# A change to a kernel

A Trainium2 kernel in raw Bass. Each change is traced through the code before it is run; then its result is given, and at the end why.

## The inputs

From the reference program:

~~~python
kernel_name = 'mk_dlrm_tower_d1_rec_r8_8ade28'
~~~

The reference program's inputs, by name, type and shape:

~~~text
r_dense_x: float32 [2048, 128]
ids: int32 [2048, 26]
tbl_0: float32 [1000, 128]
tbl_1: float32 [1000, 128]
tbl_2: float32 [1250, 128]
tbl_3: float32 [12500, 128]
tbl_4: float32 [1000, 128]
tbl_5: float32 [12500, 128]
tbl_6: float32 [125000, 128]
tbl_7: float32 [12500, 128]
tbl_8: float32 [1000, 128]
tbl_9: float32 [1000, 128]
tbl_10: float32 [12500, 128]
tbl_11: float32 [12500, 128]
tbl_12: float32 [1250, 128]
tbl_13: float32 [1000, 128]
tbl_14: float32 [1250, 128]
tbl_15: float32 [1250, 128]
tbl_16: float32 [1250, 128]
tbl_17: float32 [1000, 128]
tbl_18: float32 [1250, 128]
tbl_19: float32 [12500, 128]
tbl_20: float32 [1250, 128]
tbl_21: float32 [1000, 128]
tbl_22: float32 [1250, 128]
tbl_23: float32 [1000, 128]
tbl_24: float32 [12500, 128]
tbl_25: float32 [1250, 128]
W_top1: float32 [479, 512]
b_top1: float32 [512]
W_top2: float32 [512, 256]
b_top2: float32 [256]
W_top3: float32 [256, 1]
~~~

## The kernel

This version passes the check below. Lines that stand in the diff are not repeated here, as marked.

~~~python
from contextlib import ExitStack
import numpy as np
import concourse.bass as bass
from concourse import mybir
F32 = mybir.dt.float32
F32R = mybir.dt.float32r
F16 = mybir.dt.float16
I32 = mybir.dt.int32
ALU = mybir.AluOpType
ACT = mybir.ActivationFunctionType
P = 128
BATCH = 2048
DIM = 128
TABLES = 26
NF = TABLES + 1
TILES = BATCH // P
LAST = TILES - 1
HID1, HID2 = 512, 256
ONE_HOT = [0, 1, 4, 8, 9, 13, 17, 21, 23]
ONE_HOT_ROWS = 1000
GATHERED = [f for f in range(TABLES) if f not in ONE_HOT]
FEATURES = ONE_HOT + GATHERED + [TABLES]
NO = len(ONE_HOT)
# ... lines 24 to 41 stand in the diff
G_PER_UNIT = GROUPS // G_UNITS
BATCHES = [(t, 2) for t in range(0, TILES - 2, 2)] + [(TILES - 2, 1), (TILES - 1, 1)]
NB = len(BATCHES)
PAIRED = TILES // 2 - 1
NK = (NF - 1) // 2
ZCOLS = NF - 1
LAST_PAIRS = (NF - 1) * ZCOLS + NK
IROWS = 9
PCHUNK = IROWS * NK
PCHUNKS = NF // IROWS
N1, N2 = HID1 // P, HID2 // P
PIECES = N1 + N2 + 1
ACCS = 2
DENSE_BUFS = 3
Y_BUFS = 4
def batch_of(t):
    return t // 2 if t < LAST else NB - 1
def gathered_from(t):
    return 0 if t in (0, LAST) else NO
# ... lines 61 to 70 stand in the diff
    if t == LAST - 1:
        return [(PAIRED - 2, PIECES - 1)] if g == 0 else []
    pieces = []
    for b in range(PAIRED - 1):
        for at, j in (((2, 2), 0), ((2, 3), 1), ((3, 0), 2), ((3, 1), 3), ((3, 2), 4), ((3, 3), 5), ((4, 0), 6)):
            if (t, g) == (2 * b + at[0], at[1]):
                pieces.append((b, j))
    return pieces
UNITS = [("T", 0, u) for u in range(len(t_units(0)))]
for _t in range(TILES):
    UNITS += [("G", _t, 0), ("G", _t, 1)]
    if _t < LAST:
        UNITS += [("T", _t + 1, 0)]
    UNITS += [("G", _t, 2), ("G", _t, 3)]
    if _t < LAST:
        UNITS += [("T", _t + 1, u) for u in range(1, len(t_units(_t + 1)))]
UNIT_NO = {u: n for n, u in enumerate(UNITS)}
def act_reads(n):
    kind, _, u = UNITS[n]
    return kind == "G" or u % 2 == 0
def dve_reads(n):
    kind, _, u = UNITS[n]
    return kind == "G" or u % 2 == 1
def act_read_count(n):
    return sum(act_reads(m) for m in range(n + 1))
# ... lines 96 to 104 stand in the diff
def pair_rows():
    rows = []
    for i in range(NF):
        for k in range(1, NK + 1):
            place = NF * i + k if i < NF - 1 else LAST_PAIRS + k - 1
            a, b = sorted((FEATURES[place // ZCOLS], FEATURES[place % ZCOLS]))
            rows.append(a * (NF - 1) - a * (a - 1) // 2 + b - a - 1)
    return np.array(rows + list(range(len(rows), len(rows) + DIM)))
def dlrm(nc, dense_cols, ids, ids_rows, tables, w1, b1, w2, b2, w3, out):
    with ExitStack() as ctx:
        def sb(name, shape, dt=F32):
            return ctx.enter_context(nc.sbuf_tensor(name, shape, dt))
        def ps(name, shape):
            return ctx.enter_context(nc.psum_tensor(name, shape, F32))
        def sem(name):
# ... lines 120 to 127 stand in the diff
        dense_t = sb("dense_t", [P, DENSE_BUFS, BLOCK])
        h1 = sb("h1", [P, N1, BLOCK])
        h2 = sb("h2", [P, N2, BLOCK])
        w1_sb = sb("w1_sb", [P, PCHUNKS + 1, HID1])
        w2_sb = sb("w2_sb", [P, N1, HID2])
# ... lines 133 to 162 stand in the diff
        hi_made = sem("hi_made")
        lo_made = sem("lo_made")
        cleared = sem("cleared")
        consts_made = sem("consts_made")
        row_no_made = sem("row_no_made")
        weights_loaded = sem("weights_loaded")
        ids_spread = sem("ids_spread")
        ids_spread_act = sem("ids_spread_act")
        one_hot_made = sem("one_hot_made")
        one_hot_made_act = sem("one_hot_made_act")
        distance_made = sem("distance_made")
        minus_row_made = sem("minus_row_made")
        one_hot_used = sem("one_hot_used")
        table_read = sem("table_read")
        placed = sem("placed")
        ring_filled = sem("ring_filled")
        ring_read_act = sem("ring_read_act")
        ring_read_dve = sem("ring_read_dve")
        z_stored = [sem(f"z_stored{h}") for h in range(2)]
        pairs_loaded = [sem(f"pairs_loaded{h}") for h in range(2)]
        mlp_filled = sem("mlp_filled")
        mlp_read = sem("mlp_read")
        y_stored = [sem(f"y_stored{r}") for r in range(Y_BUFS)]
        block = ctx.enter_context(nc.Block())
        def load_table(eng, k):
# ... lines 188 to 194 stand in the diff
            first, n = t_units(t)[u]
            src = ring[UNIT_NO["T", t, u] % 2][:].rearrange("p b n -> p (b n)")[:, 0:n * P]
            return ct_features(t, first, n), src.rearrange("p (k s g) -> p k s g", k=n, s=SBLK)
# ... lines 198 to 204 stand in the diff
            at = gu * G_PER_UNIT + 4 * b
            return z[0:GCOLS, t % 2, :, at:at + 4].rearrange("p c g -> p g c")
# ... lines 207 to 216 stand in the diff
            t, n = BATCHES[b]
            return dense_t[:, t // 2 % DENSE_BUFS, t % 2 * P:(t % 2 + n) * P].rearrange(
                "p (t s g) -> p s t g", t=n, s=SBLK)
        @block.sync
        def _(sp):
            def store_z(t):
                b = batch_of(t)
                last = UNIT_NO["G", t, G_UNITS - 1]
                sp.wait_ge(ring_read_act, act_read_count(last))
                sp.wait_ge(ring_read_dve, dve_read_count(last))
                at = (t - BATCHES[b][0]) * GROUPS
                for s in range(SBLK):
                    sp.dma_start(z_dram[b][:, :, s, at:at + GROUPS],
                                 z[s * NF:(s + 1) * NF, t % 2, s * NF:s * NF + ZCOLS, :]).then_inc(z_stored[t % 2], 16)
            def load_pairs(b):
                t, n = BATCHES[b]
                if b >= 2:
                    sp.wait_ge(mlp_filled, PIECES * (b - 2) + N1)
                for tile in range(t, t + n):
                    sp.wait_ge(z_stored[tile % 2], 16 * SBLK * (tile // 2 + 1))
                cols = n * P
                start = z_dram[b][0, 0, 0, 0:1].offset
                for c in range(PCHUNKS):
                    m = min(IROWS, NF - 1 - c * IROWS)
                    src = bass.AP(z_dram[b].tensor, start + (NF * c * IROWS + 1) * cols,
                                  [[NF * cols, m], [cols, NK], [1, cols]])
                    sp.dma_start(pairs[0:m * NK, b % 2, c, 0:cols], src).then_inc(pairs_loaded[b % 2], 16)
                src = bass.AP(z_dram[b].tensor, start + LAST_PAIRS * cols, [[cols, NK], [1, cols]])
                sp.dma_start(pairs[PCHUNK - NK:PCHUNK, b % 2, PCHUNKS - 1, 0:cols], src).then_inc(
                    pairs_loaded[b % 2], 16)
            def store_y(b):
                t, n = BATCHES[b]
                sp.wait_ge(mlp_read, PIECES * (b + 1))
                dst = out[t * P:(t + n) * P, :].rearrange("(t s g) o -> o s t g", t=n, s=SBLK)
                sp.dma_start(dst, y[:, b % Y_BUFS, 0:n * P].rearrange("o (s t g) -> o s t g", s=SBLK, t=n)).then_inc(
                    y_stored[b % Y_BUFS], 16)
            sp.dma_start(idx[:, 0, :], ids[:, 0, :]).then_inc(idx_loaded[0], 16)
            sp.dma_start(ids_int, ids_rows).then_inc(ids_loaded, 16)
            for k in range(NO):
                if k >= RAW_BUFS:
                    sp.wait_ge(lo_made, k - RAW_BUFS + 1)
                load_table(sp, k)
                if k == 1:
                    sp.dma_start(idx[:, 1:TILES, :], ids[:, 1:TILES, :]).then_inc(idx_loaded[1], 16)
                if k == 4:
                    for r in range(DENSE_BUFS):
                        sp.dma_start(dense_t[:, r, :], dense_cols[:, r * BLOCK:(r + 1) * BLOCK]).then_inc(
                            dense_loaded[r], 16)
            for dst, src in (
                (w1_sb[0:PCHUNK, 0:PCHUNKS, :], w1[0:PCHUNK * PCHUNKS, :].rearrange("(c p) n -> p c n", p=PCHUNK)),
                (w1_sb[:, PCHUNKS, :], w1[PCHUNK * PCHUNKS:PCHUNK * PCHUNKS + DIM, :]),
                (w2_sb[:], w2.rearrange("(c p) n -> p c n", p=P)),
                (w3_sb[:], w3),
                (b1_sb[:], b1),
                (b2_sb[:], b2),
            ):
                sp.dma_start(dst, src).then_inc(weights_loaded, 16)
            for b, (t, n) in enumerate(BATCHES):
                for tile in range(t, t + n):
                    store_z(tile)
                load_pairs(b)
                if 1 <= b < PAIRED:
                    store_y(b - 1)
            for b in range(PAIRED - 1, NB):
                store_y(b)
            for r in range(Y_BUFS):
                sp.wait_ge(y_stored[r], 16 * len(range(r, NB, Y_BUFS)))
        @block.gpsimd
        def _(pool):
            pool.memset(ident[:], 0.0).then_inc(cleared, 1)
            pool.memset(pick[:], 0.0).then_inc(cleared, 1)
            pool.iota(row_no_i[:], [[1, CHUNKS]], base=0, channel_multiplier=CHUNKS).then_inc(consts_made, 1)
            pool.wait_ge(cleared, 2)
            pool.affine_select(out=ident[:], in_=ident[:], compare_op=ALU.not_equal, fill=1.0, base=0,
                               pattern=[[-1, P]], channel_multiplier=1).then_inc(consts_made, 1)
            pool.affine_select(out=pick[:], in_=pick[:], compare_op=ALU.not_equal, fill=1.0, base=0,
                               pattern=[[-1, NO], [0, P]], channel_multiplier=1).then_inc(consts_made, 1)
            for t in range(TILES):
# ... lines 295 to 304 stand in the diff
                        table = FEATURES[f]
# ... lines 306 to 352 stand in the diff
                        pe.wait_ge(ring_read_act, act_read_count(n - 2))
                    if dve_reads(n - 2):
                        pe.wait_ge(ring_read_dve, dve_read_count(n - 2))
# ... lines 356 to 362 stand in the diff
                                      gathered_rows(t, first + i), ident[:])
                mm.then_inc(ring_filled, 1)
            def products(t, gu):
                n = UNIT_NO["G", t, gu]
                if gu == 0:
                    pe.wait_ge(placed, t + 1)
                    last = UNIT_NO["T", t, len(t_units(t)) - 1]
                    pe.wait_ge(ring_read_act, act_read_count(last))
                    pe.wait_ge(ring_read_dve, dve_read_count(last))
                ring_free(n)
                for i in range(G_PER_UNIT):
                    g = gu * G_PER_UNIT + i
                    four = ct[:, t % 2, g].rearrange("p s f -> p (s f)")
                    mm = pe.matmul(ring[n % 2][0:GCOLS, i // 4, (i % 4) * GCOLS:(i % 4 + 1) * GCOLS], four, four,
                                   start=True, stop=True)
                mm.then_inc(ring_filled, 1)
            def mlp_piece(b, j):
                done = PIECES * b + j
                cols = BATCHES[b][1] * P
                if j == 0:
                    pe.wait_ge(pairs_loaded[b % 2], 16 * (PCHUNKS + 1) * (b // 2 + 1))
                    if b == 0:
                        pe.wait_ge(weights_loaded, 16 * 6)
                if done >= ACCS:
                    pe.wait_ge(mlp_read, done - ACCS + 1)
                if j < N1:
                    m = slice(j * P, (j + 1) * P)
                    for c in range(PCHUNKS):
                        pe.matmul(acc(b, j), w1_sb[0:PCHUNK, c, m], pairs[:, b % 2, c, 0:cols],
                                  start=(c == 0), stop=False)
                    mm = pe.matmul(acc(b, j), w1_sb[:, PCHUNKS, m], dense_view(b), start=False, stop=True)
                elif j < N1 + N2:
                    m = slice((j - N1) * P, (j - N1 + 1) * P)
                    for c in range(N1):
                        if j == N1:
                            pe.wait_ge(mlp_read, PIECES * b + c + 1)
                        mm = pe.matmul(acc(b, j), w2_sb[:, c, m], h1[:, c, 0:cols], start=(c == 0), stop=(c == N1 - 1))
                else:
                    for c in range(N2):
                        pe.wait_ge(mlp_read, PIECES * b + N1 + c + 1)
                        mm = pe.matmul(acc(b, j)[0:1, :], w3_sb[:, c:c + 1], h2[:, c, 0:cols],
                                       start=(c == 0), stop=(c == N2 - 1))
                mm.then_inc(mlp_filled, 1)
            def fill(t, g):
                for b, j in gap_pieces(t, g):
# ... lines 408 to 426 stand in the diff
                    products(t, g)
                    if g == 3 and t < LAST - 1:
                        transposes(t + 1, 1)
                        transposes(t + 1, 2)
                    for q in gap_lookups(t, g):
                        look_up(q)
                    if g == 1 and t < LAST:
                        transposes(t + 1, 0)
                    fill(t, g)
                    if g == 3 and t == LAST - 1:
                        transposes(LAST, 1)
                        for j in range(N1 - 1):
                            mlp_piece(PAIRED - 1, j)
                        transposes(LAST, 2)
                        transposes(LAST, 3)
                        mlp_piece(PAIRED - 1, N1 - 1)
            for j in range(N1, PIECES):
                mlp_piece(PAIRED - 1, j)
            for b in range(PAIRED, NB):
                for j in range(PIECES):
                    mlp_piece(b, j)
        @block.scalar
# ... lines 449 to 467 stand in the diff
            def read_products(t, gu):
                act.wait_ge(ring_filled, UNIT_NO["G", t, gu] + 1)
# ... lines 470 to 478 stand in the diff
                act.wait_ge(dense_loaded[t // 2 % DENSE_BUFS], 16 * (t // 2 // DENSE_BUFS + 1))
                at = t % 2 * P
                return act.copy(ct_features(t, NF - 1, 1)[:, 0],
                                dense_t[:, t // 2 % DENSE_BUFS, at:at + P].rearrange("p (s g) -> p s g", s=SBLK))
            def read_piece(b, j):
                cols = BATCHES[b][1] * P
                act.wait_ge(mlp_filled, PIECES * b + j + 1)
                if j < N1:
                    act.activation(h1[:, j, 0:cols], acc(b, j), ACT.Relu, bias=b1_sb[:, j:j + 1]).then_inc(mlp_read, 1)
                elif j < N1 + N2:
                    act.activation(h2[:, j - N1, 0:cols], acc(b, j), ACT.Relu, bias=b2_sb[:, j - N1:j - N1 + 1]).then_inc(
                        mlp_read, 1)
                else:
                    if b >= Y_BUFS:
                        act.wait_ge(y_stored[b % Y_BUFS], 16 * (b // Y_BUFS))
                    act.copy(y[:, b % Y_BUFS, 0:cols], acc(b, j)[0:1, :]).then_inc(mlp_read, 1)
                if j == N1 - 1 and b + DENSE_BUFS < TILES // 2:
                    r = b % DENSE_BUFS
                    at = (b + DENSE_BUFS) * BLOCK
                    act.dma_start(dense_t[:, r, :], dense_cols[:, at:at + BLOCK]).then_inc(dense_loaded[r], 16)
            def fill(t, g):
                for b, j in gap_pieces(t, g):
# ... lines 501 to 538 stand in the diff
                        read_table(q)
                    if g == 1 and t < LAST:
                        read_transposed(nxt, 0)
                    fill(t, g)
                    if g == 3 and t == LAST - 1:
                        for j in range(N1 - 1):
                            read_piece(PAIRED - 1, j)
                        read_transposed(nxt, 2)
                        read_piece(PAIRED - 1, N1 - 1)
                    if g == 1 and t < LAST:
                        mm = place_dense(nxt)
                        for k in range(early):
                            mm = place_table(nxt, k)
                        if early == tables_of:
                            mm.then_inc(placed, 1)
                    if g == 2 and t < LAST and early < tables_of:
                        for k in range(early, NO):
                            mm = place_table(nxt, k)
                        mm.then_inc(placed, 1)
            for j in range(N1, PIECES):
                read_piece(PAIRED - 1, j)
            for b in range(PAIRED, NB):
                for j in range(PIECES):
                    read_piece(b, j)
        @block.vector
        def _(dve):
            def compare(q, c):
# ... lines 566 to 582 stand in the diff
                dve.wait_ge(ring_filled, UNIT_NO["G", t, gu] + 1)
                z_free(dve, t, gu)
                dve.tensor_copy(z_view(t, gu, 1), gram_view(t, gu, 1)).then_inc(ring_read_dve, 1)
            def read_transposed(t, u):
                dve.wait_ge(ring_filled, UNIT_NO["T", t, u] + 1)
                dve.tensor_copy(*transposed_unit(t, u)).then_inc(ring_read_dve, 1)
            dve.wait_ge(consts_made, 3)
            dve.tensor_copy(row_no[:], row_no_i[:]).then_inc(row_no_made, 1)
            dve.memset(one[:], 1.0).then_inc(row_no_made, 1)
# ... lines 592 to 614 stand in the diff
    from concourse.bass_utils import run_bass_kernel_spmd
    nc = bacc.Bacc("TRN2", target_bir_lowering=False, num_devices=1, dynamic_dma_scratch_size=4096)
    ids = np.asarray(inputs["ids"])
    arrays = {name: np.asarray(inputs[name]) for name in
              ["W_top2"] + [f"tbl_{f}" for f in range(TABLES)]}
    arrays["ids"] = ids.reshape(TILES, P, TABLES).transpose(1, 0, 2)
    arrays["ids_rows"] = ids.T[ONE_HOT]
    arrays["dense_cols"] = np.asarray(inputs["r_dense_x"]).T
    arrays["W_top1"] = np.asarray(inputs["W_top1"])[pair_rows()]
    for name in ("b_top1", "b_top2", "W_top3"):
        arrays[name] = np.asarray(inputs[name]).reshape(-1, P).T
    feed, aps = {}, {}
    for name, a in arrays.items():
        a = np.ascontiguousarray(a)
        feed[f"in_{name}"] = a
        aps[name] = nc.dram_tensor(f"in_{name}", a.shape, mybir.dt.from_np(a.dtype), kind="ExternalInput").ap()
    out = nc.dram_tensor("out", (BATCH, 1), F32, kind="ExternalOutput").ap()
    dlrm(nc, aps["dense_cols"], aps["ids"], aps["ids_rows"], [aps[f"tbl_{f}"] for f in range(TABLES)],
         aps["W_top1"], aps["b_top1"], aps["W_top2"], aps["b_top2"], aps["W_top3"], out)
    return run_bass_kernel_spmd(nc, [feed], core_ids=[0]).results[0]["out"]
~~~

## The check

Each version is built for the chip and then run in the instruction-level simulator with its race detector on. The run must end, and the outputs must be finite and agree with the reference within bounds. A version can fail by a data race, a semaphore race, a deadlock, NaN or inf, wrong values, a read of memory that it has not written, or a refusal by the build. The simulator fills memory that was never written with NaN and refuses most reads of bytes that still belong to an earlier tile. The race detector takes semaphore waits and drains, with what follows from them, as order. Queue order serves between TensorE's matmuls and transposes, except in the row-tile case below; on another engine it does not order a compute instruction's write after an earlier compute instruction's read, whatever the distance. It also counts as data races, when nothing orders them, two engines on one PSUM bank and 32-partition quadrant, reads included; two matmuls from different row tiles of one tiling mode into one bank and quadrant; and two Pool instructions in which different Q7 cores both read or both write the same 16 partitions, the cores being counted from each operand's start partition. A wait on an engine's compute instruction covers its earlier compute instructions. Most reads of SBUF or PSUM bytes last written under another tensor's name are refused, padding included.

## Change 1, to the kernel above

~~~diff
--- before.py
+++ after.py
@@ -24,18 +24,22 @@
 NG = len(GATHERED)
 CHUNKS = 8
 CROWS = ONE_HOT_ROWS // CHUNKS
-OH_BUFS = 10
+OH_BUFS = 7
 RAW_BUFS = 6
 WIDE = CROWS // 16 * 16
 ACT_CHUNKS = [3, 7]
 BLOCK = 2 * P
-LOOKUPS = (TILES // 2 - 1) * NO
-HEAD_LOOKUPS = 8
+LTILES = 3
+WIDTH = LTILES * P
+BLOCKS = -(-(TILES - 2) // LTILES)
+LOOKUPS = BLOCKS * NO
+HEAD_LOOKUPS = 7
 GAPS = 4
 SBLK = 4
 GROUPS = P // SBLK
 GCOLS = SBLK * NF
-ROW_BUFS = 3
+TILE_SEMS = 3
+ROWS = 41
 T_UNIT = 8
 NT = 4
 G_UNITS = 4
@@ -61,10 +65,21 @@
 def t_units(t):
     return [(a, min(T_UNIT, TABLES - a)) for a in range(gathered_from(t), TABLES, T_UNIT)]
 def gathered_count(t, u):
-    return 16 * sum(t_units(v)[u][1] for v in range(t % ROW_BUFS, t + 1, ROW_BUFS) if u < len(t_units(v)))
+    return 16 * sum(t_units(v)[u][1] for v in range(t % TILE_SEMS, t + 1, TILE_SEMS) if u < len(t_units(v)))
+def columns_of(q):
+    first = 1 + q // NO * LTILES
+    return first * P, min(first + LTILES, LAST) * P
+def row_users(t, first, n):
+    units = []
+    for f in range(max(first, NO), first + n):
+        old = t * NG + f - NO - ROWS
+        if old >= 0:
+            units.append(("T", old // NG, (NO + old % NG - gathered_from(old // NG)) // T_UNIT))
+    return units
 def lookups_until(n):
-    gaps = GAPS * (LAST - 3) + 3
-    return min(LOOKUPS, HEAD_LOOKUPS + -(-n * (LOOKUPS - HEAD_LOOKUPS) // gaps))
+    if n <= GAPS - 1:
+        return min(NO, HEAD_LOOKUPS + n)
+    return min(LOOKUPS, NO + -(-(n - GAPS + 1) * NO // (GAPS * LTILES)))
 def gap_lookups(t, g):
     return range(lookups_until(GAPS * t + g), lookups_until(GAPS * t + g + 1))
 def gap_pieces(t, g):
@@ -96,9 +111,9 @@
 def dve_read_count(n):
     return sum(dve_reads(m) for m in range(n + 1))
 def by_act(q, c):
-    return q < HEAD_LOOKUPS and c in ACT_CHUNKS
+    return q < NO and c in ACT_CHUNKS
 def act_made_count(q, c):
-    return sum(by_act(a, d) for a in range(min(q, HEAD_LOOKUPS)) for d in range(CHUNKS)) + sum(
+    return sum(by_act(a, d) for a in range(min(q, NO)) for d in range(CHUNKS)) + sum(
         by_act(q, d) for d in range(c + 1))
 def dve_made_count(q, c):
     return CHUNKS * q + c + 1 - act_made_count(q, c)
@@ -120,8 +135,8 @@
             return ctx.enter_context(nc.semaphore(name))
         tab_hi = sb("tab_hi", [P, NO, CHUNKS, DIM], F32R)
         tab_lo = sb("tab_lo", [P, NO, CHUNKS, DIM], F32R)
-        looked_up = sb("looked_up", [P, 2, NO, BLOCK])
-        rows = sb("rows", [P, ROW_BUFS, NG, DIM])
+        looked_up = sb("looked_up", [P, 2, NO, WIDTH])
+        rows = sb("rows", [P, ROWS, DIM])
         ct = sb("ct", [P, 2, GROUPS, SBLK, NF])
         z = sb("z", [P, 2, GCOLS, GROUPS])
         pairs = sb("pairs", [PCHUNK, 2, PCHUNKS, BLOCK])
@@ -133,30 +148,30 @@
         w3_sb = sb("w3_sb", [P, N2])
         b1_sb = sb("b1_sb", [P, N1])
         b2_sb = sb("b2_sb", [P, N2])
-        one_hot = sb("one_hot", [CROWS, OH_BUFS, BLOCK], F32R)
+        one_hot = sb("one_hot", [CROWS, OH_BUFS, WIDTH], F32R)
         small = sb("small", [33, BATCH // 2])
         ids16 = small[0:NO, :].bitcast(F16)
         y = small[32:33, :].rearrange("o (r n) -> o r n", r=Y_BUFS)
         one = sb("one", [P, 1])
         minus_row = sb("minus_row", [P, CHUNKS])
-        distance = sb("distance", [CROWS, BLOCK])
         pick = sb("pick", [NO, NO, P], F16)
         row_no_i = sb("row_no_i", [P, CHUNKS], I32)
         row_no = sb("row_no", [P, CHUNKS])
         ident = sb("ident", [P, P])
         idx = sb("idx", [P, TILES, TABLES], I32)
-        raw = z[:].rearrange("p h c g -> p (h c g)")[:, 0:RAW_BUFS * CHUNKS * DIM].rearrange(
-            "p (r n) -> p r n", r=RAW_BUFS)
+        distance = h1[0:CROWS].rearrange("p c n -> p (c n)")[:, 0:WIDTH]
+        raw = [z[:, int(r < 3)].rearrange("p c g -> p (c g)")[:, r % 3 * CHUNKS * DIM:(r % 3 + 1) * CHUNKS * DIM]
+               for r in range(RAW_BUFS)]
         ids_int = ct[0:NO, 1].rearrange("p g s f -> p (g s f)")[:, 0:BATCH].bitcast(I32)
         ring = [ps(f"ring{r}", [P, 2, 512]) for r in range(2)]
-        spread_ids = ps("spread_ids", [P, 2, BLOCK])
-        table_out = ps("table_out", [P, 2, BLOCK])
+        spread_ids = ps("spread_ids", [P, 512])
+        table_out = ps("table_out", [P, 512])
         mlp = [ps(f"mlp{r}", [P, 2, BLOCK]) for r in range(2)]
         z_dram = [nc.dram_tensor(f"z_dram{b}", [NF, ZCOLS, SBLK, n * GROUPS], F32, kind="Internal").ap()
                   for b, (_, n) in enumerate(BATCHES)]
         idx_loaded = [sem(f"idx_loaded{i}") for i in range(2)]
         dense_loaded = [sem(f"dense_loaded{r}") for r in range(DENSE_BUFS)]
-        gathered = [[sem(f"gathered{r}_{u}") for u in range(NT)] for r in range(ROW_BUFS)]
+        gathered = [[sem(f"gathered{r}_{u}") for u in range(NT)] for r in range(TILE_SEMS)]
         ids_loaded = sem("ids_loaded")
         ids_converted = sem("ids_converted")
         raw_loaded = [sem(f"raw_loaded{r}") for r in range(RAW_BUFS)]
@@ -188,7 +203,7 @@
             src = tables[ONE_HOT[k]].rearrange("(p c) d -> p (c d)", c=CHUNKS)
             r = k % RAW_BUFS
             for a, b in ((0, WIDE), (WIDE, CROWS)):
-                eng.dma_start(raw[a:b, r, :], src[a:b, :]).then_inc(raw_loaded[r], 16)
+                eng.dma_start(raw[r][a:b, :], src[a:b, :]).then_inc(raw_loaded[r], 16)
         def ct_features(t, first, n):
             return ct[:, t % 2].rearrange("p g s f -> p f s g")[:, first:first + n]
         def transposed_unit(t, u):
@@ -198,7 +213,7 @@
         def gathered_rows(t, f):
             if f < NO:
                 return looked_up[:, 1].rearrange("p k n -> p (k n)")[:, f * DIM:(f + 1) * DIM]
-            return rows[:, t % ROW_BUFS, f - NO, :]
+            return rows[:, (t * NG + f - NO) % ROWS, :]
         def gram_view(t, gu, b):
             return ring[UNIT_NO["G", t, gu] % 2][0:GCOLS, b, 0:4 * GCOLS].rearrange("p (g c) -> p g c", g=4)
         def z_view(t, gu, b):
@@ -207,10 +222,19 @@
         def z_free(eng, t, gu):
             if gu == 0 and t >= 2:
                 eng.wait_ge(z_stored[t % 2], 16 * SBLK * (t // 2))
-        def ids_bank(q):
-            return ring[1][:, 0, :].rearrange("p (r n) -> p r n", r=2) if q in (2, 3) else spread_ids[:]
+        def ids_of(q):
+            a, b = columns_of(q)
+            return spread_ids[:, 0:b - a]
+        def ids_for_act(q):
+            a, b = columns_of(q)
+            return mlp[1][:].rearrange("p r n -> p (r n)")[:, 0:b - a]
+        def hot(q, c):
+            a, b = columns_of(q)
+            return one_hot[:, (q * CHUNKS + c) % OH_BUFS, 0:b - a]
         def table_bank(q):
-            return (mlp[0] if q < HEAD_LOOKUPS and q % 2 else table_out)[:, 0, :]
+            a, b = columns_of(q)
+            bank = mlp[0][:].rearrange("p r n -> p (r n)") if q < NO and q % 2 else table_out
+            return bank[:, 0:b - a]
         def acc(b, j):
             return mlp[(PIECES * b + j) % ACCS][:, 0, 0:BATCHES[b][1] * P]
         def dense_view(b):
@@ -295,10 +319,9 @@
                 if t < 2:
                     pool.wait_ge(idx_loaded[t], 16)
                 for u, (first, n) in enumerate(t_units(t)):
-                    if t >= ROW_BUFS:
-                        old = min(max(0, first + n - 1 - gathered_from(t - ROW_BUFS)) // T_UNIT,
-                                  len(t_units(t - ROW_BUFS)) - 1)
-                        pool.wait_ge(ring_filled, UNIT_NO["T", t - ROW_BUFS, old] + 1)
+                    users = row_users(t, first, n)
+                    if users:
+                        pool.wait_ge(ring_filled, max(UNIT_NO[user] for user in users) + 1)
                     if t == LAST and u == 0:
                         pool.wait_ge(placed, LAST - 2)
                     for f in range(first, first + n):
@@ -306,47 +329,42 @@
                         pool.indirect_dma_start(
                             gathered_rows(t, f), None, tables[table],
                             bass.IndirectOffsetOnAxis(ap=idx[:, t, table:table + 1], axis=0)).then_inc(
-                                gathered[t % ROW_BUFS][u], 16)
+                                gathered[t % TILE_SEMS][u], 16)
         @block.tensor
         def _(pe):
-            def spread_pair(bank, p):
-                for q in range(2 * p, min(2 * p + 2, LOOKUPS)):
-                    at = q // NO * BLOCK + P
-                    mm = pe.matmul(bank[:, q % 2, :], pick[:, q % NO, :], ids16[:, at:at + BLOCK],
-                                   start=True, stop=True)
-                return mm
-            def spread(p):
-                if p >= 2:
-                    pe.wait_ge(one_hot_made, dve_made_count(1 if p == 2 else 2 * p - 1, CHUNKS - 1))
-                if 2 * p < LOOKUPS:
-                    spread_pair(ids_bank(2 * p), p).then_inc(ids_spread, 1)
-            def spread_act(p):
-                if p:
-                    pe.wait_ge(one_hot_made_act, act_made_count(2 * p - 1, CHUNKS - 1))
-                spread_pair(mlp[1], p).then_inc(ids_spread_act, 1)
+            def spread(q):
+                if q == LOOKUPS:
+                    return
+                if q:
+                    pe.wait_ge(one_hot_made, dve_made_count(q - 1, CHUNKS - 1))
+                if q == NO:
+                    pe.wait_ge(ids_converted, 2)
+                a, b = columns_of(q)
+                pe.matmul(ids_of(q), pick[:, q % NO, :], ids16[:, a:b], start=True, stop=True).then_inc(ids_spread, 1)
+            def spread_act(q):
+                if q:
+                    pe.wait_ge(one_hot_made_act, act_made_count(q - 1, CHUNKS - 1))
+                a, b = columns_of(q)
+                pe.matmul(ids_for_act(q), pick[:, q % NO, :], ids16[:, a:b], start=True, stop=True).then_inc(
+                    ids_spread_act, 1)
             def look_up(q):
                 k = q % NO
                 if q < NO:
                     pe.wait_ge(lo_made, q + 1)
-                if q > HEAD_LOOKUPS and q % 2:
-                    spread((q + 1) // 2)
                 for c in range(CHUNKS):
                     if by_act(q, c):
                         pe.wait_ge(one_hot_made_act, act_made_count(q, c))
                     else:
                         pe.wait_ge(one_hot_made, dve_made_count(q, c))
-                    if 3 < q < HEAD_LOOKUPS and q % 2 and c == CHUNKS - 2:
-                        spread((q + 1) // 2)
+                    if c == (ACT_CHUNKS[-1] - 1 if q < NO else CHUNKS - 1):
+                        spread(q + 1)
+                    if q < NO - 1 and c == ACT_CHUNKS[-1]:
+                        spread_act(q + 1)
                     if c == 0 and q >= 2:
-                        pe.wait_ge(table_read, q - 1 if q < HEAD_LOOKUPS else q)
-                    hot = one_hot[:, (q * CHUNKS + c) % OH_BUFS, :]
-                    pe.matmul(table_bank(q), tab_hi[0:CROWS, k, c, :], hot, start=(c == 0), stop=False)
-                    pe.matmul(table_bank(q), tab_lo[0:CROWS, k, c, :], hot, start=False,
+                        pe.wait_ge(table_read, q - 1 if q < NO else q)
+                    pe.matmul(table_bank(q), tab_hi[0:CROWS, k, c, :], hot(q, c), start=(c == 0), stop=False)
+                    pe.matmul(table_bank(q), tab_lo[0:CROWS, k, c, :], hot(q, c), start=False,
                               stop=(c == CHUNKS - 1)).then_inc(one_hot_used, 1)
-                if q == 1:
-                    spread(2)
-                if q < HEAD_LOOKUPS - 1 and q % 2:
-                    spread_act((q + 1) // 2)
             def ring_free(n):
                 if n >= 2:
                     if act_reads(n - 2):
@@ -356,7 +374,7 @@
             def transposes(t, u):
                 first, count = t_units(t)[u]
                 n = UNIT_NO["T", t, u]
-                pe.wait_ge(gathered[t % ROW_BUFS][u], gathered_count(t, u))
+                pe.wait_ge(gathered[t % TILE_SEMS][u], gathered_count(t, u))
                 ring_free(n)
                 for i in range(count):
                     mm = pe.transpose(ring[n % 2][:, i // 4, (i % 4) * P:(i % 4 + 1) * P],
@@ -408,19 +426,15 @@
                     mlp_piece(b, j)
             pe.wait_ge(consts_made, 3)
             pe.wait_ge(ids_converted, 1)
+            spread_act(0)
             spread(0)
-            spread_act(0)
-            spread(1)
             for q in range(HEAD_LOOKUPS):
-                if q == 7:
-                    pe.wait_ge(ids_converted, 2)
                 look_up(q)
                 if q == 2:
                     transposes(0, 0)
                 if q == 4:
                     transposes(0, 1)
-                if q == 6:
-                    transposes(0, 2)
+            transposes(0, 2)
             transposes(0, 3)
             for t in range(TILES):
                 for g in range(GAPS):
@@ -449,19 +463,24 @@
         def _(act):
             def read_table(q):
                 act.wait_ge(one_hot_used, CHUNKS * (q + 1))
-                act.copy(looked_up[:, q // NO % 2, q % NO, :], table_bank(q)).then_inc(table_read, 1)
+                a, b = columns_of(q)
+                act.copy(looked_up[:, q // NO % 2, q % NO, 0:b - a], table_bank(q)).then_inc(table_read, 1)
             def compare(q, c):
                 n = act_made_count(q, c) - 1
-                act.wait_ge(ids_spread_act, q // 2 + 1)
+                a, b = columns_of(q)
+                act.wait_ge(ids_spread_act, q + 1)
                 if n:
                     act.wait_ge(one_hot_made_act, n)
-                act.activation(distance[:], mlp[1][0:CROWS, q % 2, :], ACT.Abs,
+                act.activation(distance[:, 0:b - a], ids_for_act(q)[0:CROWS, :], ACT.Abs,
                                bias=minus_row[0:CROWS, c:c + 1]).then_inc(distance_made, 1)
                 act.wait_ge(distance_made, n + 1)
                 if q * CHUNKS + c >= OH_BUFS:
                     act.wait_ge(one_hot_used, q * CHUNKS + c - OH_BUFS + 1)
-                act.activation(one_hot[:, (q * CHUNKS + c) % OH_BUFS, :], distance[:], ACT.Relu,
+                act.activation(hot(q, c), distance[:, 0:b - a], ACT.Relu,
                                bias=one[0:CROWS, :], scale=-1.0).then_inc(one_hot_made_act, 1)
+            def compare_chunks(q):
+                for c in ACT_CHUNKS:
+                    compare(q, c)
             def read_transposed(t, u):
                 act.wait_ge(ring_filled, UNIT_NO["T", t, u] + 1)
                 act.copy(*transposed_unit(t, u)).then_inc(ring_read_act, 1)
@@ -470,9 +489,9 @@
                 z_free(act, t, gu)
                 act.copy(z_view(t, gu, 0), gram_view(t, gu, 0)).then_inc(ring_read_act, 1)
             def place_table(t, k):
-                b = (t - 1) // 2
+                b = (t - 1) // LTILES
                 act.wait_ge(table_read, b * NO + k + 1)
-                at = (t - 1) % 2 * P
+                at = (t - 1) % LTILES * P
                 return act.copy(ct_features(t, k, 1)[:, 0],
                                 looked_up[:, b % 2, k, at:at + P].rearrange("p (s g) -> p s g", s=SBLK))
             def place_dense(t):
@@ -501,38 +520,42 @@
                     read_piece(b, j)
             def split_high(k):
                 act.wait_ge(raw_loaded[k % RAW_BUFS], 32 * (k // RAW_BUFS + 1))
-                act.copy(tab_hi[0:CROWS, k].rearrange("p c d -> p (c d)"), raw[0:CROWS, k % RAW_BUFS, :]).then_inc(
+                act.copy(tab_hi[0:CROWS, k].rearrange("p c d -> p (c d)"), raw[k % RAW_BUFS][0:CROWS, :]).then_inc(
                     hi_made, 1)
             act.wait_ge(ids_loaded, 16)
-            act.copy(ids16[:, P:P + BLOCK], ids_int[:, P:P + BLOCK]).then_inc(ids_converted, 1)
-            split_high(0)
-            split_high(1)
+            act.copy(ids16[:, P:P + WIDTH], ids_int[:, P:P + WIDTH]).then_inc(ids_converted, 1)
             act.wait_ge(row_no_made, 2)
             act.activation(minus_row[:], row_no[:], ACT.Copy, scale=-1.0).then_inc(minus_row_made, 1)
             act.wait_ge(minus_row_made, 1)
-            for k in range(HEAD_LOOKUPS):
-                if k + 2 < NO:
-                    split_high(k + 2)
-                if k >= 1:
-                    read_table(k - 1)
-                compare(k, ACT_CHUNKS[0])
-                compare(k, ACT_CHUNKS[1])
-                if k == 2:
-                    act.copy(ids16[:, P + BLOCK:BATCH], ids_int[:, P + BLOCK:BATCH]).then_inc(ids_converted, 1)
+            split_high(0)
+            compare_chunks(0)
+            split_high(1)
+            for k in range(1, HEAD_LOOKUPS):
+                split_high(k + 1)
+                read_table(k - 1)
+                compare_chunks(k)
                 if k == 3:
                     read_transposed(0, 0)
-                if k == HEAD_LOOKUPS - 1:
-                    read_transposed(0, 2)
+                if k == 4:
+                    act.copy(ids16[:, P + WIDTH:BATCH], ids_int[:, P + WIDTH:BATCH]).then_inc(ids_converted, 1)
             place_dense(0).then_inc(placed, 1)
             read_table(HEAD_LOOKUPS - 1)
-            act.wait_ge(lo_made, NO)
-            act.wait_ge(weights_loaded, 16 * 6)
+            read_transposed(0, 2)
+            compare_chunks(HEAD_LOOKUPS)
+            act.wait_ge(lo_made, RAW_BUFS)
             for t in range(TILES):
                 nxt = t + 1
                 tables_of = NO if 0 < nxt < LAST else 0
-                early = min(tables_of, lookups_until(GAPS * t + 2) - (nxt - 1) // 2 * NO)
+                early = min(tables_of, lookups_until(GAPS * t + 2) - (nxt - 1) // LTILES * NO)
+                if t == 1:
+                    act.wait_ge(lo_made, NO)
+                if t == 2:
+                    act.wait_ge(weights_loaded, 16 * 6)
                 for g in range(GAPS):
                     read_products(t, g)
+                    if t == 0 and g < NO - HEAD_LOOKUPS - 1:
+                        split_high(HEAD_LOOKUPS + 1 + g)
+                        compare_chunks(HEAD_LOOKUPS + 1 + g)
                     if g == 3 and t < LAST - 1:
                         read_transposed(nxt, 2)
                     for q in gap_lookups(t, g):
@@ -566,17 +589,16 @@
                 if by_act(q, c):
                     return
                 if c == 0:
-                    dve.wait_ge(ids_spread, q // 2 + 1)
+                    dve.wait_ge(ids_spread, q + 1)
                 if q * CHUNKS + c >= OH_BUFS:
                     dve.wait_ge(one_hot_used, q * CHUNKS + c - OH_BUFS + 1)
-                dve.tensor_scalar(one_hot[:, (q * CHUNKS + c) % OH_BUFS, :], ids_bank(q)[0:CROWS, q % 2, :],
-                                  row_no[0:CROWS, c:c + 1], None, ALU.is_equal).then_inc(one_hot_made, 1)
+                dve.tensor_scalar(hot(q, c), ids_of(q)[0:CROWS, :], row_no[0:CROWS, c:c + 1], None, ALU.is_equal).then_inc(one_hot_made, 1)
             def compare_table(q):
                 for c in range(CHUNKS):
                     compare(q, c)
             def split_low(k):
                 dve.wait_ge(hi_made, k + 1)
-                dve.tensor_tensor(tab_lo[0:CROWS, k].rearrange("p c d -> p (c d)"), raw[0:CROWS, k % RAW_BUFS, :],
+                dve.tensor_tensor(tab_lo[0:CROWS, k].rearrange("p c d -> p (c d)"), raw[k % RAW_BUFS][0:CROWS, :],
                                   tab_hi[0:CROWS, k].rearrange("p c d -> p (c d)").bitcast(F32),
                                   ALU.subtract).then_inc(lo_made, 1)
             def read_products(t, gu):
@@ -592,23 +614,24 @@
             dve.wait_ge(row_no_made, 2)
             split_low(0)
             for k in range(HEAD_LOOKUPS):
-                for c in range(CHUNKS):
-                    compare(k, c)
-                    if c == ACT_CHUNKS[0]:
-                        split_low(k + 1)
+                compare_table(k)
+                if k == HEAD_LOOKUPS - 1:
+                    read_transposed(0, 3)
+                split_low(k + 1)
                 if k == 5:
                     read_transposed(0, 1)
-            dve.wait_ge(lo_made, NO)
-            read_transposed(0, 3)
-            for q in gap_lookups(0, 0)[:1]:
-                compare_table(q)
+            compare_table(HEAD_LOOKUPS)
             for t in range(TILES):
                 for g in range(GAPS):
                     read_products(t, g)
                     if g == GAPS - 1 and t < LAST:
                         for u in range(1, len(t_units(t + 1)), 2):
                             read_transposed(t + 1, u)
-                    for q in [*gap_lookups(t, g)[1:], *gap_lookups(t, g + 1)[:1]]:
+                    if t == 0 and g < NO - HEAD_LOOKUPS - 1:
+                        split_low(HEAD_LOOKUPS + 1 + g)
+                    if t == 1 and g == 0:
+                        dve.wait_ge(lo_made, NO)
+                    for q in gap_lookups(t, g + 1):
                         compare_table(q)
 def kernel(**inputs):
     import concourse.bacc as bacc
~~~

### Trace

1. Hunks in order.
- Constants: OH_BUFS 10→7, LTILES=3, WIDTH=384, BLOCKS=ceil(14/3)=5, LOOKUPS=45, HEAD_LOOKUPS 8→7, ROWS=41, TILE_SEMS=3.
- Scheduling: `columns_of`, `row_users` and a new `lookups_until`; `by_act` now covers q<9.
- SBUF: `looked_up` [P,2,9,384], `rows` [P,41,128], `one_hot` [125,7,384]. `distance` becomes a view of h1, and `raw` a list of views in the z halves.
- PSUM: `spread_ids` and `table_out` become one 512-column bank each, with accessors `ids_of`, `ids_for_act` and `table_bank`; `hot` is the accessor of `one_hot` in SBUF.
- Pool: the slot wait comes from `row_users`; the semaphores are indexed by t%3.
- PE: ids are spread one lookup at a time; the head is rearranged.
- ACT: `compare_chunks`, head order, moved waits on lo_made and weights_loaded.
- DVE: whole-table compares; every lookup of gap g+1 is compared after the products of gap g.

2. SBUF space is near the limit, so in bytes per partition: tab_hi+tab_lo 73728, looked_up 27648, rows 20992, ct 27648, z 27648, pairs 6144, dense_t 3072, h1 4096, h2 2048, w1 8192, w2 4096, one_hot 10752, small 4096, pick 2304, ident 512, idx 1664. That is 224640. The small ones (w3, b1, b2, one, three of 32 bytes) add 132, or 224 if rounded to 32, giving at most 224864. The Trainium skill's SBUF page gives 224 KiB active = 229376; less the kernel's 4096 scratch that is 225280. It fits by a few hundred bytes. PSUM: ring 4 banks, spread_ids 1, table_out 1, mlp 2 = 8.

3. Are raw's views safe against z? r=0..2 lie in half 1 and r=3..5 in half 0; 3·1024=3072 ≤ 108·32=3456. Tile 0 writes half 0. ACT has `act.wait_ge(lo_made, RAW_BUFS)`, and DVE waits on ring_filled, which follows PE's lo_made≥7. Tables 6..8 reuse half 1, which tile 1 writes after `wait_ge(lo_made, NO)` on both engines. Closed.

4. `distance` in h1: the last compare reads it before its one_hot_made_act increment. PE waits for that in look_up(8), and the first read_piece waits on mlp_filled, which is later. Same tensor name, ordered.

5. Row ring: slot (17t+x)%41. For a middle tile from t=3 on, u=0 has old rows (t-3, x+10) up to (t-2, 0), so the wait is on T(t-2,0). u=1 waits T(t-2,1), and u=2 (x=16) waits T(t-2,1). Each is later than T(t-3,u), so the reused semaphore has been consumed too. For t=15, u=0 has no users, but placed≥13 and tile 14's wait on T(12,1) cover T(12,0). u=1 gets T(12,2), u=2 T(13,0), u=3 T(13,1). No fault.

6. looked_up halves: block 2 first writes half 0 at q=18. lookups_until(15)=18 and lookups_until(16)=19, so that is gap (3,3). Block 0 is last placed at t=2, and products(3,0) waits for placed≥4, so it is ordered. Tile 15's raw gathers use half 1 after placed≥13, once tile 12 is placed; block 4 uses half 0. Block 1 is complete by gap (3,2), as lookups_until(15)=18 requires.

7. Head, can it stall with 7 one-hot slots? Table k has chunks 3 and 7 on ACT. ACT's compare(k,7) needs one_hot_used ≥ 8k+1, which is look_up(k) chunk 0. That needs lo_made k+1, DVE chunk 0 and table_read k-1, all issued earlier. compare(7,7) needs 57, supplied by look_up(7) c0 after products(0,0); that needs placed 1 and the reads of T(0,2) and T(0,3), which come before. compare(8,7) needs 65: look_up(8) c0 needs lo_made 9 and table_read 7, and DVE's split_low(8) comes before compare_table(8). The head runs through.

8. First lookup done wholly by DVE: lookups_until gives 7,8,9,9 for n=0..3 and 9+ceil(9/12)=10 for n=4. So gap (0,2) is empty and gap (0,3) is q=9. DVE at t=0, g=2 runs `read_products(0,2)` and then `for q in gap_lookups(t, g + 1): compare_table(q)`, which is compare_table(9). Its ids are there, since spread(9) is issued in look_up(8) at c=6. Chunk c waits for one_hot_used ≥ 72+c-7+1 = 66+c. Chunk 6 needs 72, and look_ups 0..8 give exactly 72. Chunk 7 needs 73, which is the increment of look_up(9) chunk 0.

9. Can PE reach look_up(9) c0 with DVE held there? PE at (0,3) issues products(0,3), then `if g == 3 and t < LAST - 1: transposes(t + 1, 1)` and `transposes(t + 1, 2)`, and only then `for q in gap_lookups(t, g): look_up(q)`. Unit numbers: T0 = 0..3, G00=4, G01=5, T10=6, G02=7, G03=8, T11=9, T12=10.
- products(0,3), unit 8, needs unit 6 read by ACT: available.
- transposes(1,1), unit 9, needs unit 7 read by both: DVE did read_products(0,2) before comparing.
- transposes(1,2), unit 10, calls ring_free(10) and needs unit 8 read. dve_reads(8) is true, and dve_read_count(8) counts units 1,3,4,5,7,8 = 6.
DVE has made 5 increments. The sixth is in read_products(0,3), at g=3, behind compare_table(9).

10. Does anything else raise either count? one_hot_used is incremented only by look_up's second matmul, and PE is in order. ring_read_dve is incremented only by DVE's reads. DVE waits for used≥73 behind PE's unit 10, and PE waits for ring_read_dve≥6 behind DVE's chunk 7. The cycle does not depend on timing. With 10 slots the same chunk would have needed only 70, so shrinking below CHUNKS=8 creates it. The PE order and these waits stand in the printed lines or in the diff.

11. Remaining banks: table_out for q≥9 waits for table_read≥q. spread(q+1) waits for all DVE compares of q, and mlp[1] for the ACT compares. No conflict is seen before the stall.

12. Forecast: aliases, slots, space and banks hold. A certain circular wait between DVE (one_hot_used 73) and PE (ring_read_dve 6) at tile 0, gap 3 is met first, so the kernel is expected to deadlock.

Verdict before the run: it deadlocks (chance of passing: 3 in 100).

### Result

The version deadlocked.

~~~text
DeadlockException: Deadlock detected!
simulate(): machine quiescent with 12 timeline(s) still parked — deadlock:
  Core 0: DVE waits for PE, PE waits for DVE.
  Core 0: DVE is stuck at I-4877 (TensorScalarPtr, kernel.py:595): one_hot_used (Sem137) is 72 and must be >= 73. PE I-1563 (Matmult, kernel.py:366) would add 1, but comes 3 instructions after I-1559, where PE is stuck; 287 more instructions would add to it.
  Core 0: PE is stuck at I-1559 (Matmult, kernel.py:380): ring_read_dve (Sem142) is 5 and must be >= 6. DVE I-4879 (TensorCopy, kernel.py:607) would add 1, but comes 1 instruction after I-4877, where DVE is stuck; 76 more instructions would add to it.
  Core 0: ACT is stuck at I-4053 (TensorCopy, kernel.py:486): ring_filled (Sem140) is 10 and must be >= 11. PE I-1559 (Matmult, kernel.py:380) would add 1, but PE is stuck at it; 103 more instructio
~~~

## Trying a fix

Steps 8 to 10 found this. DVE's `one_hot_used` 72 of 73 is step 8's chunk 7 of lookup 9; PE's `ring_read_dve` 5 of 6 is step 9's `transposes(1, 2)`. Issuing `look_up` before that transpose cuts the circle; an eighth slot would cost 1536 bytes, and only a few hundred remain.

~~~diff
--- before.py
+++ after.py
@@ -442,7 +442,8 @@
                     if g == 3 and t < LAST - 1:
                         transposes(t + 1, 1)
-                        transposes(t + 1, 2)
                     for q in gap_lookups(t, g):
                         look_up(q)
+                    if g == 3 and t < LAST - 1:
+                        transposes(t + 1, 2)
                     if g == 1 and t < LAST:
                         transposes(t + 1, 0)
~~~

Before each gap-3 lookup PE now needs only the gap-2 products read, which DVE does before comparing. ACT reaches `read_transposed(nxt, 2)` while `look_up(q)` runs, but that lookup needs only the earlier table read. Unit order, counts and space stay. Gaps 0 to 2 put no unread product unit before the lookup. The risk left is a fault in later tiles that the stall hid; a pass is likely. Chance of passing: 88 in 100.

The patched version passed the check.

The run confirms the cause: the patched version passed in the simulator (it was not run on a chip). No wait is added or dropped. It gives up issuing `transposes(t + 1, 2)` ahead of the gap-3 lookup. Moving DVE's gap-3 compare behind `read_products(t, 3)` is another place (not run). The forecast's first "needs only" is false: before a gap-3 lookup PE also waits for ACT's read of unit T(t+1,0) in `products(t, 3)` and for the gathered rows in `transposes(t + 1, 1)`. Its second holds only for what ACT supplies, since `look_up(q)` also waits for DVE's `one_hot_made`; and it holds because no gap has more than one lookup, so no lookup needs a table read that stands behind `read_transposed(nxt, 2)`.

## Why change 1 failed

The rule comes from the code: each engine's stream is in order and the waits are plain counts, so a producer must not wait for a slot that its consumer frees only after work that stands later in that producer's own stream. Before the change the ring held more slots than one lookup has chunks, so earlier lookups freed enough. The Trainium skill's page on debugging hangs lists unsatisfiable semaphore waits as a cause, so a chip would hang too (not run).

The trace in hindsight. Steps 8 to 10 decided it and hold. One sentence of step 3 is false: DVE does not write tile 1's products after its `wait_ge(lo_made, NO)`, since at t = 1, g = 0 that wait stands after `read_products(t, g)`. The step's conclusion still holds for DVE, because read_products(1,0) waits on ring_filled for products(1,0), which PE issues after look_up(8) has waited for lo_made 9. Every line marked as left out of the kernel stands in the diff, so step 10's claim that nothing else raises the two counts rests on printed code. The message's counts fit it: 72, 1 and 287 make the 45 · 8 = 360 increments of the lookups, and 5, 1 and 76 make DVE's 82 reads of the ring. The patched version keeps the 7 slots, the raw and `distance` views and the 41-row ring, so the check found no fault in them.

To carry over. When a ring shrinks below the number of items one call produces, compute the last item's wait and see whether the consumer that frees the slot stands, in its own queue, behind a wait that the producer meets only after that call.
